# A change to a kernel

A Trainium2 kernel in raw Bass. Each change is traced through the code before it is run; then its result is given, and at the end why.

## The inputs

From the reference program:

~~~python
kernel_name = 'mk_conv_preact_d4_conv_nchw16_02b452'
~~~

The reference program's inputs, by name, type and shape:

~~~text
x: float32 [4, 16, 512, 512]
L0_conv_blk1_w1: float32 [1, 3, 5, 5]
L0_conv_blk1_b1: float32 [1]
L0_conv_blk1_w2: float32 [1, 3, 5, 5]
L0_conv_blk1_b2: float32 [1]
L0_conv_blk1_w3: float32 [1, 3, 5, 5]
L0_conv_blk1_b3: float32 [1]
L0_conv_blk1_a: float32 []
L0_conv_blk1_b: float32 []
L0_conv_blk1_c: float32 []
L0_conv_blk2_w1: float32 [1, 3, 5, 5]
L0_conv_blk2_b1: float32 [1]
L0_conv_blk2_w2: float32 [1, 3, 5, 5]
L0_conv_blk2_b2: float32 [1]
L0_conv_blk2_w3: float32 [1, 3, 5, 5]
L0_conv_blk2_b3: float32 [1]
L0_conv_blk2_a: float32 []
L0_conv_blk2_b: float32 []
L0_conv_blk2_c: float32 []
L1_conv_weight_int8: float32 [16, 16, 3, 3]
L1_conv_scale_weight: float32 [16]
L1_conv_bias: float32 [16]
L3_conv_w_real: float32 [16, 16, 3, 3]
L3_conv_w_imag: float32 [16, 16, 3, 3]
L3_conv_b_real: float32 [16]
L3_conv_b_imag: float32 [16]
~~~

## The kernel

This version passes the check below. Parts that the changes do not touch are left out, as marked.

~~~python
from contextlib import ExitStack
from dataclasses import dataclass
import numpy as np
import concourse.bass as bass
from concourse import mybir
F32 = mybir.dt.float32
F16 = mybir.dt.float16
ALU = mybir.AluOpType
ACT = mybir.ActivationFunctionType
AX = mybir.AxisListType
NB, NC, NH, NW = 4, 16, 512, 512
PAD = 8
# ... lines 13 to 16 left out
DX = [-8, -4, -2, -1, 0, 1, 2, 4, 8]
GS = 32.0
YS = 1024.0
WS = 1024.0
NPIX = 2 * NH * NW
MAGIC = 12582912.0
def split16(a):
    hi = a.astype(np.float16)
    return hi, (a - hi.astype(np.float64)).astype(np.float16)
def constants():
# ... lines 27 to 30 left out
        h8, s = ((1, 0), (0, 0), (1, 1), (0, 1))[row // 8 + 1]
        v8 = row + 8 * h8 - 16 * s
        return 8 * (2 * v8 + chan % 2) + 4 * s + 2 * h8 + chan // 2
    sel = np.zeros((27, 3, 32, 128), np.float32)
    for var, bk in enumerate((0, 8, 31)):
        for v in range(16):
            for m in range(2):
# ... lines 38 to 49 stand in the diff
    th = 2 * np.pi / NW
    for p in range(128):
        r, ch = p // 16, p % 16
        rep[ch, p] = 1
        pt[p, r] = 1
        pt[p, 8 + ch // 2] = 1
        pt[p, 16 + ch // 2] = 64 * 512.0 / NPIX
# ... lines 57 to 64 left out
    hs = 8 * np.arange(64)[None, :] + (np.arange(128) // 16)[:, None]
    chs = np.stack([np.cos(th * hs), np.sin(th * hs)], 1).astype(np.float32)
    c["chs"] = np.stack([chs, np.roll(chs, 64, 0)], 1)
    w = np.arange(NW)
    wp = np.stack([w[0::2], w[1::2]])
    c["cs"] = np.stack([np.cos(th * wp), np.sin(th * wp)]).astype(np.float32)
    n = np.arange(NW)
    kern = np.zeros(NW)
    for j in range(1, NW // 2):
        kern += 2.0 / NW * np.sin(th * j * n)
    kern[0::2] = 0
    hil = np.zeros((128, 2, 2, 260))
    for pi in range(2):
        for k in range(2):
            win = 2 * (128 * k + np.arange(128)) + pi
            wout = 2 * np.arange(256) + 1 - pi
            hil[:, pi, k, :256] = WS * kern[(wout[None, :] - win[:, None]) % NW]
            hil[:, pi, k, 256] = WS / NW * np.sin(th * win)
            hil[:, pi, k, 257] = WS * 2 / NW
            hil[:, pi, k, 258] = -WS / NW * np.cos(th * win)
            hil[:, pi, k, 259] = -WS / NW * np.sin(th * win)
    c["hil"] = np.stack(split16(hil), 1)
    phi = np.zeros((48, 64, 128))
    for o in range(16):
        for r in range(8):
            hh = 8 * np.arange(64) + r
            phi[o, :, r * 16 + o] = -16
            phi[16 + o, :, r * 16 + o] = -16 * np.cos(th * hh)
            phi[32 + o, :, r * 16 + o] = -16 * np.sin(th * hh)
    hi, lo = split16(phi)
    c["phi"] = np.concatenate([hi, hi, lo[16:48]])
    c["id16"] = np.eye(128, dtype=np.float16)
    c["id32"] = np.eye(128, dtype=np.float32)
    c["band"] = (np.abs(np.arange(144)[None, :] - 8 - np.arange(128)[:, None]) <= 8).astype(np.float16)
# ... lines 99 to 111 left out
        self.sem, self.n = sem, 0
# ... lines 113 to 116 left out
def dram(t, off, ap):
    return bass.AP(tensor=t.tensor, offset=t.offset + off, ap=ap)
def over(t, dims):
    return bass.AP(tensor=t.tensor, offset=t.offset, ap=[list(t.ap[0])] + dims)
# ... lines 121 to 134 left out
        sb = self.sb
        self.ones = sb(top, "ones", [128, 128], F32)
        self.pt = sb(top, "pt", [128, 64], F32)
        self.cscale = sb(top, "cscale", [128, 2], F32)
        self.cbias = sb(top, "cbias", [128, 2], F32)
# ... lines 140 to 153 left out
    def sb(self, ctx, name, shape, dt):
        return ctx.enter_context(self.nc.sbuf_tensor(name, shape, dt))
    def ps(self, ctx, name, shape, dt=F32):
        return ctx.enter_context(self.nc.psum_tensor(name, shape, dt))
    def sem(self, name):
        return self.top.enter_context(self.nc.semaphore(name))
# ... lines 160 to 162 left out
        self.sem = sem
# ... lines 164 to 166 left out
    def step(self, v, ins):
        self.tick(ins)
        v.wait_ge(self.sem, self.tick.n)
        return self.tick.n
# ... lines 171 to 179 left out
def root_step(s, ch_sem, at, s_root, ve, sq):
    s.wait_ge(ch_sem, at)
    s.activation(sq, ve, ACT.Sqrt).then_inc(s_root, 1)
def inverse(v, ch, s_root, n_root, tot, c2, col):
    at = ch.step(v, v.tensor_scalar(c2[:, 1:2], tot, 1e-30, None, ALU.max))
    v.wait_ge(s_root, n_root)
    ch.step(v, v.reciprocal(c2[:, 3:4], c2[:, 2:3]))
    ch.step(v, v.tensor_scalar(col[:, 0:1], c2[:, 3:4], WS, None, ALU.mult))
    ch.step(v, v.reciprocal(col[:, 1:2], col[:, 0:1]))
    return at
def spread_v(v, ch, K, mv, psum, n, s_pe, base):
# ... lines 191 to 193 left out
    ch.step(v, v.tensor_tensor(d, mv[:, :, 0], K.mean[:, 0:n], ALU.subtract))
    ch.step(v, v.tensor_tensor(d, d, d, ALU.mult))
    marks.append(ch.step(v, v.tensor_tensor(d, d, mv[:, :, 1], ALU.add)))
# ... lines 197 to 199 left out
def spread_p(p, ch_sem, marks, K, mv, psum, n, s_pe):
    p.wait_ge(ch_sem, marks[0])
    p.matmul(psum[:, 0:n], K.ones[:, :], mv[:, :, 0], start=True, stop=True).then_inc(s_pe, 1)
    p.wait_ge(ch_sem, marks[1])
    p.matmul(psum[:, 0:n], K.ones[:, :], K.f_t[0][:, 0:n], start=True, stop=True).then_inc(s_pe, 1)
def own(v, ch, K, dst, tab, tmp):
# ... lines 206 to 209 left out
    ch.step(v, v.tensor_reduce(dst, tv, AX.X, ALU.add))
def layer0(K):
    nc, a, k, top = K.nc, K.a, K.k, K.top
    sb, ps, sem = K.sb, K.ps, K.sem
    xs, ys, x, x1 = K.xs, K.ys, K.x, K.x1
    f_t, rstd, ones, pt = K.f_t, K.rstd, K.ones, K.pt
    cscale, cbias, wq, swq, gm, vm, sv, blhs = K.cscale, K.cbias, K.wq, K.swq, K.gm, K.vm, K.sv, K.blhs
    NU = NB * 16
    NG = 8 * NB
    with ExitStack() as ctx:
        xin = [sb(ctx, f"a_x{i}", [128, 2, 2048], F32) for i in range(2)]
        h = sb(ctx, "a_hl", [128, 8, 2, PW], F16)
        wc = [sb(ctx, f"wc{i}", [128, 2, 2, 3, 9, 32], F16) for i in range(2)]
# ... lines 223 to 235 left out
        tt_ = [sb(ctx, f"c_t{i}", [128, 512], F32) for i in range(3)]
        chs = sb(ctx, "w_chs", [128, 2, 2, 64], F32)
        mw = [sb(ctx, f"w_mw{i}", [128, 2, n], F32) for i, n in enumerate((48, 80))]
        mwh = [sb(ctx, f"w_mwh{i}", [128, 2, n], F16) for i, n in enumerate((48, 80))]
        wt = [sb(ctx, f"w_wt{i}", [128, 1792], F16) for i in range(2)]
        yt = [sb(ctx, f"c_y{i}", [128, 4, 2, PW], F16) for i in range(2)]
# ... lines 242 to 256 stand in the diff
        pp = ps(ctx, "c_p", [128, 4, 512])
        pq = ap[:, 16:512]
        w_ld, w_p, w_rt, w13_ld, w13_p, w13_rt, a_v = (sem(n) for n in ("w0_ld", "w0_p", "w0_rt", "w13_ld", "w13_p", "w13_rt", "a_v"))
        a_ld = [sem(f"a_ld{i}") for i in range(2)]
        a_sd, a_bn, a_p, a_rt, a_g, a_hi, a_lo, a_pad, w_sw = (sem("a_" + n) for n in ("sd", "bn", "p", "rt", "g", "hi", "lo", "pad", "sw"))
        c_ld = [sem(f"c_ld{i}") for i in range(2)]
        c_yd = [sem(f"c_yd{i}") for i in range(2)]
# ... lines 264 to 270 stand in the diff
        def place(u):
            blk, r = divmod(u, NU)
            b, q = divmod(r, 16)
            return blk, b, q // 2, q % 2
        def stage_of(u, g):
            nxt, half = (u + 1) // 2 + 2, u % 2
            return (nxt, (g + 2) % 4) if nxt < NG and g // 2 == half else (None, None)
        def rows(t, u, m, row, chan):
            blk, b, p, half = place(u)
            return dram(t, b * NC * NH * NW + (2 * p + m) * chan + 256 * half * row, [[row, 64], [64 * row, 4], [1, NW]])
        def pair(b, g, slot=0, bk=0):
            return ((b * 9 + g) * 16 * 2 + slot) * CP + bk * RW
        def n_xs(i):
            return 16 * sum(2 + (r % 8 in (0, 7)) for r in range(i))
        def n_ys(u):
            return 16 * sum(8 + 4 * (place(r)[2] in (0, 7)) for r in range(u % 2, u, 2))
        def n_win(u):
            return 32 * sum(1 + (place(r)[2] == 0) for r in range(u % 2, u + 1, 2))
        def table_of(u):
            return u - 8 if 0 <= u - 8 < 64 else None
        def xwin(u):
            return xin[u % 2][:, 0, :].rearrange("p (g w) -> p g w", w=NW)
# ... lines 293 to 298 stand in the diff
        with nc.Block() as block:
            @block.vector
            def _(v):
                def v0(i):
                    v.wait_ge(a_ld[i % 2], 128 * (i // 2 + 1))
                    for j in range(8):
                        v.bn_stats(ast[:, j, :], xin[i % 2][:, j // 4, 512 * (j % 4):512 * (j % 4) + 512]).then_inc(a_bn, 1)
                    v.wait_ge(a_bn, 8 * (i + 1))
                    mark["m", i] = ch.step(v, v.bn_aggr(am[:, 0, :], ast[:, :, :].rearrange("p a b -> p (a b)")))
                def v1(i):
                    v.wait_ge(a_p, 2 * i + 1)
                    ch.step(v, v.tensor_scalar(amm[:, 0:1], ap[:, 0:1], 1.0 / 128, None, ALU.mult))
                    ch.step(v, v.tensor_tensor(d0, am[:, :, 0], amm[:, 0:1], ALU.subtract))
                    mark["d", i] = ch.step(v, v.scalar_tensor_tensor(d0, d0, d0, am[:, :, 1], ALU.mult, ALU.add))
                def v2(i):
                    v.wait_ge(a_p, 2 * i + 2)
                    ch.step(v, v.tensor_scalar(f_t[1][:, 0:1], ap[:, 1:2], 1.0 / 128, None, ALU.mult))
                    mark["rt", i] = root(v, ch, a_rt, i + 1, ve, sq, r0, t0, f_t[1][:, 0:1], rstd[:, 0:1], EPS5)
                    ch.step(v, v.tensor_scalar(amm[:, 1:2], rstd[:, 0:1], GS, None, ALU.mult))
                    xv = xin[i % 2][:, :, :].rearrange("p c n -> p (c n)")
                    v.tensor_scalar(xv, xv, amm[:, 0:1], amm[:, 1:2], ALU.subtract, ALU.mult).then_inc(a_g, 1)
                    v.wait_ge(a_g, i + 1)
                def v3(i):
                    xr, (hi, lo) = views(i)
                    v.wait_ge(a_hi, i + 1)
# ... lines 324 to 352 stand in the diff
                    return ch.step(v, v.tensor_tensor(o, i0, i1, op))
                def ts(o, i0, s, op=ALU.mult, s2=None, op2=None):
                    if op2 is None:
                        return ch.step(v, v.tensor_scalar(o, i0, s, s2, op))
                    return ch.step(v, v.tensor_scalar(o, i0, s, s2, op, op2))
                def six(u_r, u_i, outs):
                    ts(outs[0], u_r[:, :, 1], 1.0)
                    ts(outs[1], u_i[:, :, 1], -1.0)
                    tt(outs[2], u_r[:, :, 0], u_r[:, :, 2], ALU.add)
                    tt(outs[3], u_i[:, :, 0], u_i[:, :, 2], ALU.add)
                    ts(outs[3], outs[3], -1.0)
                    tt(outs[4], u_i[:, :, 0], u_i[:, :, 2], ALU.subtract)
                    tt(outs[5], u_r[:, :, 0], u_r[:, :, 2], ALU.subtract)
                def channel_weights():
# ... lines 367 to 371 left out
                    for ro in range(8):
                        for ky in range(3):
                            ri = ro + ky - 1
                            if 0 <= ri < 8:
                                dst = qf[:, :, 16 * ro:16 * ro + 16]
                                ch.step(v, v.scalar_tensor_tensor(dst, rq[:, ky], pt[:, ri:ri + 1], dst, ALU.mult, ALU.add))
                    ch.step(v, v.tensor_copy(wq[:, 0], qf[:, :, :]))
                    ch.step(v, v.tensor_tensor(wq[:, 1], qf[:, :, :], wq[:, 0], ALU.subtract))
                    ch.step(v, v.memset(qf[:, :, :], 0.0))
                    for s_, to, ky in ((0, 0, 0), (1, 112, 2)):
                        q0, q2 = qf[:, 0, to:to + 16], qf[:, 1, to:to + 16]
                        ts(q0, rq[:, ky, 0], pt[:, 40 + s_:41 + s_])
                        ch.step(v, v.scalar_tensor_tensor(q0, rq[:, ky, 1], pt[:, 42 + s_:43 + s_], q0, ALU.mult, ALU.add))
                        ts(q2, rq[:, ky, 2], pt[:, 40 + s_:41 + s_])
                    ch.step(v, v.tensor_copy(K.whq[:, 0], qf[:, 0:2]))
                    ch.step(v, v.tensor_tensor(K.whq[:, 1], qf[:, 0:2], K.whq[:, 0], ALU.subtract))
                    ts(ur[:, 0], rr[:, 1], 1.0)
                    tt(ur[:, 1], rr[:, 0], rr[:, 2], ALU.add)
                    tt(ur[:, 2], rj[:, 0], rj[:, 2], ALU.subtract)
                    ts(ui[:, 0], rj[:, 1], 1.0)
                    tt(ui[:, 1], rj[:, 0], rj[:, 2], ALU.add)
                    tt(ui[:, 2], rr[:, 2], rr[:, 0], ALU.subtract)
# ... lines 394 to 397 left out
                    mark["g3"] = ch.step(v, v.tensor_reduce(c2b[:, 0:1], tfb[:, :], AX.X, ALU.add))
                def scaled_weights():
# ... lines 400 to 419 left out
                    tt(vm[:, 1], vf[:, :, :], vm[:, 0], ALU.subtract)
                    ts(blhs[:, :], blhs[:, :], sv[0:2, 0:1], ALU.mult, GS, ALU.mult)
                    ts(sv[:, 1:2], sv[:, 1:2], 1.0 / GS)
                    v.wait_ge(w_c, 16)
                def table(ht, z):
# ... lines 425 to 428 left out
                    v.scalar_tensor_tensor(m0, src[1], chs[:, z, 0, ht:ht + 1], src[0], ALU.mult, ALU.add).then_inc(w_f, 1)
                    v.wait_ge(w_f, w0 + 1)
                    v.scalar_tensor_tensor(m1, src[2], chs[:, z, 1, ht:ht + 1], m0, ALU.mult, ALU.add).then_inc(w_f, 1)
                    v.wait_ge(w_f, w0 + 2)
                    if ht:
                        v.wait_ge(w_t, 6 * (ht - 1) + 2 + 4 * z)
                    v.tensor_copy(mwh[z][:, 0], mw[z][:, 1]).then_inc(w_f, 1)
                    v.wait_ge(w_f, w0 + 3)
                    v.tensor_tensor(mwh[z][:, 1], mw[z][:, 1], mwh[z][:, 0], ALU.subtract).then_inc(w_f, 1)
                def halves(u, g):
                    n = 4 * u + g
                    y, tl = yt[u % 2], tt_[n % 3]
                    hi, lo = y[:, g, 0, PAD:PAD + NW], y[:, g, 1, PAD:PAD + NW]
# ... lines 442 to 444 left out
                    v.tensor_scalar(hi, tl[:, :], YS, None, ALU.mult).then_inc(c_hi, 1)
                    v.wait_ge(c_hi, n + 1)
                    v.scalar_tensor_tensor(lo, tl[:, :], YS, hi, ALU.mult, ALU.subtract).then_inc(c_lo, 1)
                def total(u, g):
                    blk, b, p, half = place(u)
# ... lines 450 to 453 left out
                    v.tensor_tensor(xw[:, g, :], tl[:, :], xw[:, g, :], ALU.add).then_inc(c_lo, 1)
# ... lines 455 to 458 left out
                def extremes(u):
                    blk, b, p, half = place(u)
                    r = u - NU
                    flat = xwin(u).rearrange("p g w -> p (g w)")
                    v.tensor_reduce(K.x1max[:, r:r + 1], flat, AX.X, ALU.max).then_inc(c_mm, 1)
                    v.tensor_reduce(K.x1min[:, r:r + 1], flat, AX.X, ALU.min).then_inc(c_mm, 1)
                    if half == 1:
                        v.wait_ge(c_bn, 4 * (r + 1))
                        v.bn_aggr(K.mv1[:, r // 2, :], st[:, :, :].rearrange("p a b -> p (a b)")).then_inc(c_ag, 1)
# ... lines 468 to 479 stand in the diff
                    for g in range(4):
                        i, s = stage_of(u, g)
                        if i is not None:
                            (v0, v1, v2, v3)[s](i)
                        if (u, g) == (2, 3):
                            channel_weights()
# ... lines 486 to 489 left out
                        if table_of(u) is not None and g % 2 == 0:
                            table(table_of(u), g // 2)
                        (total if blk else halves)(u, g)
                    if blk:
                        extremes(u)
            @block.tensor
            def _(p):
                def p0(i):
                    p.wait_ge(a_v, mark["m", i])
                    p.matmul(ap[:, 0:1], ones[:, :], am[:, :, 0], start=True, stop=True).then_inc(a_p, 1)
                def p1_(i):
                    p.wait_ge(a_v, mark["d", i])
                    p.matmul(ap[:, 1:2], ones[:, :], d0, start=True, stop=True).then_inc(a_p, 1)
                def products(u, g):
                    blk, b, pr, half = place(u)
                    n = 4 * u + g
                    pg, buf, wu = pp[:, n % 4, :], win[half], wc[pr % 2]
# ... lines 507 to 512 left out
                    for di, dx in enumerate(DX):
                        for z, (wl, xl) in enumerate(((0, 0), (0, 1), (1, 0))):
                            for j in range(4):
                                bk = 4 * g + j
                                var = 0 if (half, bk) == (0, 0) else (2 if (half, bk) == (1, 15) else 1)
                                t = p.matmul(
                                    pg[32 * j:32 * j + 32, :], wu[:, blk, wl, var, di, :],
                                    buf[:, bk, xl * PW + PAD + dx:xl * PW + PAD + dx + NW],
# ... lines 521 to 542 stand in the diff
                for u in range(2 * NU):
                    for g in range(4):
                        i, s = stage_of(u, g)
                        products(u, g)
                        if s == 0:
                            p0(i)
                        if s == 1:
                            p1_(i)
                        if (u, g) == (2, 2):
                            p.wait_ge(w13_ld, 160)
                            p.wait_ge(a_v, mark["v", 2])
                            p.matmul(pq[:, 0:432], rep[:, :], w16[:, :, :].rearrange("p j n -> p (j n)"), start=True, stop=True).then_inc(w13_p, 1)
                        if (u, g) == (3, 1):
                            p.wait_ge(a_v, mark["g3"])
                            p.wait_ge(a_v, mark["v", 3])
                            p.matmul(pq[:, 0:1], ones[:, :], c2b[:, 0:1], start=True, stop=True).then_inc(w13_p, 1)
            @block.scalar
            def _(s):
                def hi(i):
# ... lines 562 to 565 left out
                    s.activation(hi_, xr, ACT.Copy).then_inc(a_hi, 1)
                def evict(u, g):
                    blk, b, _, half = place(u)
                    n = 4 * u + g
                    s.wait_ge(c_pe, n + 1)
                    if n >= 3:
# ... lines 572 to 583 stand in the diff
                        i, st_ = stage_of(u, g)
                        if st_ == 2:
                            root_step(s, a_v, mark["rt", i], a_rt, ve, sq)
                        if (u, g) == (4, 3):
                            root_step(s, a_v, mark["sv"], w13_rt, c2b[:, 1:2], c2b[:, 2:3])
                        evict(u, g)
                        if st_ == 2:
                            hi(i)
            @block.gpsimd
            def _(q):
                def mirror(i):
                    hv = h[:, :, :, :].rearrange("p r l w -> p (r l) w")
                    q.wait_ge(a_lo, i + 1)
                    for to, fr in pads:
                        q.tensor_copy(hv[:, :, to], hv[:, :, fr]).then_inc(a_pad, 1)
                def table(ht, z):
                    wx = wt[ht % 2][:, 384 * z:384 * z + 384].rearrange("p (l f r o) -> p l f r o", l=2, f=3, o=16)
                    mt = wt[ht % 2][:, 768:1792].rearrange("p (l f r o) -> p l f r o", l=2, f=4, o=16)
                    q.wait_ge(w_f, 8 * ht + 4 * z + 4)
                    if ht >= 2 and z == 0:
                        q.wait_ge(w_td[ht % 2], 16 * (ht // 2))
                    for l in range(2):
                        row = over(pt[:, 28:32], [[0, 3], [1, 4], [0, 16]])
                        if z == 0:
                            q.tensor_tensor(wx[:, l], over(mwh[0][:, l, :], [[16, 3], [0, 4], [1, 16]]), row, ALU.mult).then_inc(w_t, 1)
                            continue
                        q.tensor_tensor(wx[:, l], over(mwh[1][:, l, :], [[32, 3], [0, 4], [1, 16]]), row, ALU.mult).then_inc(w_t, 1)
                        q.tensor_tensor(mt[:, l], over(mwh[1][:, l, 16:80], [[16, 4], [0, 8], [1, 16]]),
                                        over(pt[:, 32:40], [[0, 4], [1, 8], [0, 16]]), ALU.mult).then_inc(w_t, 1)
                mirror(0)
                mirror(1)
                for u in range(2 * NU):
                    for g in range(4):
# ... lines 617 to 619 left out
                        if table_of(u) is not None and g % 2 == 0:
                            table(table_of(u), g // 2)
                    if u < NU:
                        hv = yt[u % 2][:, :, :, :].rearrange("p r l w -> p (r l) w")
                        q.wait_ge(c_lo, 4 * u + 4)
                        for to, fr in pads:
                            q.tensor_copy(hv[:, :, to], hv[:, :, fr]).then_inc(c_pad, 1)
            @block.sync
            def _(e):
                def load_x(i):
                    b, g = divmod(i, 8)
                    if i >= 2:
                        e.wait_ge(a_lo, i - 1)
                    for c, r in ((c, r) for c in range(2) for r in range(4)):
                        e.dma_start(xin[i % 2][:, c, NW * r:NW * r + NW],
                                    dram(x, ((b * NC + 2 * g + c) * NH + 16 * r) * NW, [[NW, 16], [64 * NW, 8], [1, NW]])).then_inc(a_ld[i % 2], 16)
                def store_xs(i):
                    b, g = divmod(i, 8)
                    e.wait_ge(a_pad, 2 * (i + 1))
                    for c, gp, slot in [(0, g, 1), (1, g + 1, 0)] + [(1, 0, 0)] * (g == 0) + [(0, 8, 1)] * (g == 7):
                        e.dma_start(dram(xs, pair(b, gp, slot), [[VP, 16], [4 * RW, 8], [1, 4 * RW]]),
                                    h[:, 4 * c:4 * c + 4].rearrange("p r l w -> p (r l w)")).then_inc(a_sd, 16)
                def load(u):
                    blk, b, p, half = place(u)
# ... lines 644 to 650 stand in the diff
                        e.wait_ge(c_yd[0], n_ys(r))
                        e.wait_ge(c_yd[1], n_ys(r + 1))
                    else:
                        e.wait_ge(a_sd, n_xs(8 * b + min(7, p + 1) + 1))
                    for gp in (0, 1) if p == 0 else (p + 1,):
                        for h8 in range(2):
                            e.dma_start(win[half][gp % 2 + 2 * h8:128:4].rearrange("p k w -> p (k w)"),
                                        dram(src, pair(b, gp, 0, 16 * half) + h8 * (8 * VP - RW), [[CP, 16], [RW, 2], [1, 16 * RW]])).then_inc(c_ld[half], 16)
# ... lines 659 to 667 left out
                def store_y(u):
                    blk, b, p, half = place(u)
                    e.wait_ge(c_pad, 2 * (u + 1))
                    for j in (0, 2, 1, 3):
                        y = yt[u % 2][32 * j:32 * j + 32].rearrange("p r l w -> p r (l w)")
                        for m, gp, slot in [(0, p, 1), (1, p + 1, 0)] + [(1, 0, 0)] * (p == 0) + [(0, 8, 1)] * (p == 7):
                            e.dma_start(dram(ys, pair(b, gp, slot, 16 * half + j), [[VP, 16], [4 * RW, 4], [1, RW]]), y[m::2]).then_inc(c_yd[u % 2], 16)
                def store_x1(u):
                    e.wait_ge(c_lo, 4 * u + 4)
                    blk, b, p, half = place(u)
                    for m, z in ((m, z) for m in range(2) for z in range(2)):
# ... lines 679 to 692 stand in the diff
                e.dma_start(w16[:, 0, :].rearrange("i (o t) -> i o t", o=16), a["L1_conv_weight_int8"].rearrange("o i y x -> i o (y x)")).then_inc(w13_ld, 16)
                for j, nm in ((1, "L3_conv_w_real"), (2, "L3_conv_w_imag")):
                    e.dma_start(w16[:, j, :], a[nm].rearrange("i o y x -> i (o y x)")).then_inc(w13_ld, 16)
                for nm, j in (("L1_conv_scale_weight", 0), ("L1_conv_bias", 1)):
                    e.dma_start(swq[:, j:j + 1], dram(a[nm], 0, [[0, 8], [1, 16], [1, 1]])).then_inc(w13_ld, 16)
                e.dma_start(K.bf[:, :], dram(a["L1_conv_bias"], 0, [[0, 128], [1, 16]])).then_inc(w13_ld, 16)
                e.dma_start(chs[:, :, :, :], k["chs"]).then_inc(w_c, 16)
                e.wait_ge(a_v, mark["blhs"])
                for j, nm in enumerate(("L3_conv_b_real", "L3_conv_b_imag")):
                    e.dma_start(blhs[j:j + 1, 0:16], a[nm].rearrange("(p n) -> p n", p=1)).then_inc(w13_ld, 16)
# ... lines 703 to 711 stand in the diff
                for u in range(2 * NU):
                    blk, b, p, half = place(u)
                    nxt = (u + 1) // 2 + 2
                    for g in range(4):
                        i, s = stage_of(u, g)
                        if s == 3:
# ... lines 718 to 722 left out
                    if blk:
# ... lines 724 to 726 left out
                    if table_of(u) is not None:
                        ht = table_of(u)
                        e.wait_ge(w_t, 6 * (ht + 1))
                        e.dma_start(K.wtab[ht], wt[ht % 2][:, :]).then_inc(w_td[ht % 2], 16)
                    if half == 0 and nxt + 2 < NG:
                        load_x(nxt + 2)
# ... lines 733 to 735 left out
def layer1(K, F):
    nc, k = K.nc, K.k
    sb, ps, sem = K.sb, K.ps, K.sem
    f_t, rstd, mean, ones, pt = K.f_t, K.rstd, K.mean, K.ones, K.pt
# ... lines 740 to 743 left out
    with ExitStack() as ctx:
# ... lines 745 to 755 left out
        p1 = pp[:, 0, :]
        xin = [sb(ctx, f"d_x{i}", [128, 4, NW], F32) for i in range(NXD)]
        tq = [sb(ctx, f"d_t{i}", [128, 4, NW], F32) for i in range(NR)]
        qt = [sb(ctx, f"d_q{i}", [128, 4, NW + 2], F16) for i in range(NQ)]
        hq = [sb(ctx, f"d_h{i}", [128, 2, NW + 2], F16) for i in range(3)]
        sx = sb(ctx, "d_sx", [128, 4, NW], F32)
        sq_ = sb(ctx, "d_sq", [128, 4, NW + 2], F16)
# ... lines 763 to 771 left out
        ch = Chain(d_v)
        mark = {}
        with nc.Block() as block:
            @block.vector
            def _(v):
                def close(n):
# ... lines 778 to 780 left out
                    v.scalar_tensor_tensor(xj, pp[:, 4 * (i % 2) + j, :], sm[:, 3:4], xj, ALU.mult, ALU.add).then_inc(d_x, 1)
# ... lines 782 to 858 left out
            def _(p):
# ... lines 860 to 883 left out
                p.transpose(p1[0:64, 0:128], mx[:, :, :].rearrange("p a b -> p (a b)"), id32[:, :]).then_inc(d_p, 1)
                p.wait_ge(d_v, mark["mxd"])
                p.matmul(p1[:, 0:64], ones[0:64, :], mxd[:, :], start=True, stop=True).then_inc(d_p, 1)
# ... lines 887 to 890 left out
                for m in ("own1", "own2"):
                    p.wait_ge(d_v, mark[m])
                    p.matmul(p1[:, 0:32], ones[:, :], f_t[0][:, 0:32], start=True, stop=True).then_inc(d_p, 1)
            @block.scalar
            def _(s):
                def seam():
                    s.wait_ge(d_sl, 128)
                    s.wait_ge(d_v, mark["seam"])
                    s.activation(sx[:, :, :], sx[:, :, :], ACT.Identity, bias=qv[:, 1:2], scale=qv[:, 0:1]).then_inc(d_sn, 1)
# ... lines 900 to 902 left out
                    s.activation(sq_[:, :, 1:NW + 1], sx[:, :, :], ACT.Identity, bias=down[:, 0:1]).then_inc(d_sc, 1)
                def scale_in(i):
# ... lines 905 to 908 left out
                    s.activation(tq[i % NR][:, :, :], xin[i % NXD][:, :, :], ACT.Identity, bias=qb[:, b:b + 1], scale=qr[:, b:b + 1]).then_inc(d_n, 1)
# ... lines 910 to 934 left out
            def _(q):
# ... lines 936 to 944 left out
            def _(e):
# ... lines 946 to 956 left out
                def load_seams():
                    e.wait_ge(d_z, 1)
                    for b in range(NB):
                        for s_, row, j in ((0, 127, 1), (1, 0, 0)):
                            e.dma_start(sx[32 * b + 16 * s_:32 * b + 16 * s_ + 16, j:j + 3, :].rearrange("p a w -> p (a w)"),
                                        dram(K.x1[b], (row * NC * 4 + s_) * NW, [[4 * NW, 16], [1, 3 * NW]])).then_inc(d_sl, 16)
                def halo(i):
# ... lines 964 to 976 left out
                    for z in range(2):
                        for t in range(2):
                            for s_, src in enumerate((above, below)):
                                p0 = 64 * z + 32 * t + 16 * s_
# ... lines 981 to 986 left out
                e.dma_start(F.cs[:, :, :, :], dram(k["cs"], 0, [[0, 128], [1, 1024]])).then_inc(F.sem, 16)
# ... lines 988 to 1000 left out
def layer2(K):
    nc, k = K.nc, K.k
    sb, ps, sem = K.sb, K.ps, K.sem
# ... lines 1004 to 1007 left out
    with ExitStack() as ctx:
# ... lines 1009 to 1014 left out
        v0 = [sb(ctx, f"e_v0{i}", [128, NW], F32) for i in range(2)]
# ... lines 1016 to 1019 left out
        pv = ps(ctx, "e_pv", [128, 4, 512])
# ... lines 1021 to 1024 left out
        e_c, e_v, e_p, e_rt, e_g, e_hi, e_lo, e_pv, e_vh, e_v0, e_v0l, e_vl, e_po, e_x, e_bn, e_ag, e_pm, e_mo = (
            sem("e_" + n) for n in ("c", "v", "p", "rt", "g", "hi", "lo", "pv", "vh", "v0", "v0l", "vl", "po", "x", "bn", "ag", "pm", "mo"))
        ch = Chain(e_v)
        mark = {}
        def cols(j):
            return max(0, 128 * j - 8), min(512, 128 * j + 136)
        with nc.Block() as block:
            @block.vector
            def _(v):
                def first(i):
                    for wb in range(1, 4):
                        n = 4 * i + wb
                        v.wait_ge(e_vh, n + 1)
                        v.scalar_tensor_tensor(vl[i % 2][:, 1, wb, :], pv[:, wb, :], 1.0 / 17, vl[i % 2][:, 0, wb, :], ALU.mult, ALU.subtract).then_inc(e_vl, 1)
                def second(i):
                    xi, s = xin[i % NXE], st[i % 2]
                    for hb in range(4):
                        n = 4 * i + hb
                        v.wait_ge(e_po, n + 1)
                        v.scalar_tensor_tensor(xi[:, hb, :], po[:, n % 3, :], 1.0 / (17 * GS), xi[:, hb, :], ALU.mult, ALU.add).then_inc(e_x, 1)
# ... lines 1045 to 1053 left out
                v3, v2 = nb[:, :].rearrange("p (b c) -> p b c", c=NC), nb[:, :].rearrange("p (t c) -> p t c", c=2)
# ... lines 1055 to 1079 left out
            def _(p):
# ... lines 1081 to 1130 left out
            def _(s):
                def prepare(i):
# ... lines 1133 to 1138 left out
                    s.activation(g[:, :, :], xi[:, :, :], ACT.Identity, bias=nb[:, i:i + 1], scale=rstd[:, t_:t_ + 1]).then_inc(e_g, 1)
# ... lines 1140 to 1142 left out
                    s.activation(h[:, 0], g[:, :, :], ACT.Copy).then_inc(e_hi, 1)
                def first(i):
                    for wb in range(4):
# ... lines 1146 to 1149 left out
                        s.activation(vl[i % 2][:, 0, wb, :], pv[:, wb, :], ACT.Copy, scale=1.0 / 17).then_inc(e_vh, 1)
                        if wb == 0:
                            if i >= 2:
                                s.wait_ge(e_v0l, i - 1)
                            s.activation(v0[i % 2][:, :], pv[:, 0, :], ACT.Copy, scale=1.0 / 17).then_inc(e_v0, 1)
                def third(i):
# ... lines 1156 to 1158 left out
                    s.activation(mo[i % 2][:, :], pm[:, :], ACT.Copy).then_inc(e_mo, 1)
# ... lines 1160 to 1171 left out
            def _(q):
                def prepare(i):
                    h = hl[i % 3]
                    q.wait_ge(e_hi, i + 1)
                    q.tensor_tensor(h[:, 1], gt[i % 2][:, :, :], h[:, 0], ALU.subtract).then_inc(e_lo, 1)
                prepare(0)
                prepare(1)
                for z in range(NI):
                    q.wait_ge(e_v0, z + 1)
                    q.tensor_tensor(vl[z % 2][:, 1, 0, :], v0[z % 2][:, :], vl[z % 2][:, 0, 0, :], ALU.subtract).then_inc(e_v0l, 1)
# ... lines 1182 to 1184 left out
            def _(e):
# ... lines 1186 to 1214 left out
def layer3(K, F):
    nc, k, out = K.nc, K.k, K.out
    sb, ps, sem = K.sb, K.ps, K.sem
# ... lines 1218 to 1223 left out
    with ExitStack() as ctx:
        fm = sb(ctx, "f_m", [128, 2, 4], F32)
        fr = sb(ctx, "f_r", [128, 2, 4], F32)
# ... lines 1227 to 1253 left out
        ch = Chain(f_v)
        mark = {}
# ... lines 1256 to 1272 left out
        with nc.Block() as block:
            @block.vector
            def _(v):
                def sums(i):
                    xi = part(i, 0)
                    v.wait_ge(sl[i], 64)
                    for z in range(1, 4):
                        if z > 1:
                            v.wait_ge(f_sum, 3 * i + z - 1)
                        v.tensor_tensor(xi[0:48, :], xi[0:48, :], part(i, z)[0:48, :], ALU.add).then_inc(f_sum, 1)
                def low(i):
                    n, h = item(i)[2], place(i)[0]
                    v.wait_ge(f_hi, i + 1)
                    v.tensor_tensor(h[0:n, 1, :, 0:256], par(gt[i % 3][0:n, :]), h[0:n, 0, :, 0:256], ALU.subtract).then_inc(f_lo, 1)
                def q_low(i):
                    n, qq = item(i)[2], place(i)[1]
                    v.wait_ge(f_qh, i + 1)
                    v.scalar_tensor_tensor(qq[0:n, 1], qp[0:n, :, 0:260], 1.0 / WS, qq[0:n, 0], ALU.mult, ALU.subtract).then_inc(f_ql, 1)
# ... lines 1291 to 1305 left out
                def finish(i):
# ... lines 1307 to 1309 left out
                    if is_sum:
                        av = a0[0:n].rearrange("p a i -> p (a i)")
                        v.wait_ge(f_y0, 2 * (i + 1))
                        v.tensor_tensor(a0[0:n], a0[0:n], a1[0:n], ALU.add).then_inc(f_os, 1)
# ... lines 1314 to 1318 left out
                        v.scalar_tensor_tensor(et[:, b % 2, :], av, 1.0 / 16, es[0:48, b, :], ALU.mult, ALU.subtract).then_inc(f_os, 1)
                    else:
                        v.wait_ge(f_ax, i - NB + 1)
                        v.tensor_tensor(par(xi[:, :]), a1[:, :, :], a0[:, :, :], ALU.add).then_inc(f_o, 1)
# ... lines 1323 to 1349 left out
            def _(p):
# ... lines 1351 to 1466 left out
            def _(s):
                def normal(i):
# ... lines 1469 to 1476 left out
                    s.activation(gt[i % 3][0:n, :], source(i)[0:n, :], ACT.Identity,
                                 bias=fm[0:n, v, b:b + 1], scale=fr[0:n, v, b:b + 1]).then_inc(f_g, 1)
                def high(i):
# ... lines 1480 to 1483 left out
                    s.activation(h[0:n, 0, :, 0:256], par(gt[i % 3][0:n, :]), ACT.Copy).then_inc(f_hi, 1)
                def turn(i):
# ... lines 1486 to 1491 left out
                    if i < NB:
                        s.activation(Tv[:, :, 0:n], tv[:, :, 0:n], ACT.Copy).then_inc(f_gt, 1)
                    else:
                        s.activation(Tv.rearrange("p z (h n) -> p z h n", h=2), tv.rearrange("p z (h n) -> p z h n", h=2)[:, :, 1::-1], ACT.Copy).then_inc(f_gt, 1)
                def hilbert(i):
# ... lines 1497 to 1500 left out
                    s.activation(qq[0:n, 0], qp[0:n, :, 0:260], ACT.Copy, scale=1.0 / WS).then_inc(f_qh, 1)
                def correct(s_):
# ... lines 1503 to 1508 left out
                    s.activation(k_[0:n, :, 0:6], kv, ACT.Copy).then_inc(f_k, 1)
                    if s_:
                        s.activation(k_[0:n, :, 6:8], kv[:, :, 2:4], ACT.Identity, bias=K.swq[:, 1:2], scale=inv(NB * s_)).then_inc(f_k, 1)
                    else:
                        s.activation(k_[0:n, :, 6:8], kv[:, :, 2:4], ACT.Identity, scale=inv(0)).then_inc(f_k, 1)
                def mix(i):
# ... lines 1515 to 1518 left out
                    for z in range(2):
                        s.activation(y0[i % 3][0:n, z], P[0:n, 0, 256 * z:256 * z + 256], ACT.Identity,
                                     bias=k_[0:n, 6 + z:7 + z], scale=inv(i)).then_inc(f_y0, 1)
# ... lines 1522 to 1540 left out
            def _(q):
                def add_x(i):
                    q.wait_ge(f_y0, 2 * (i + 1))
                    q.tensor_tensor(y0[i % 3][:, :, :], y0[i % 3][:, :, :], par(xin[i % NXF][:, :]), ALU.add).then_inc(f_ax, 1)
                def add_waves(i):
# ... lines 1546 to 1548 left out
                    q.tensor_tensor(t1[i % 3][0:n], t1[i % 3][0:n], t2[i % 2][0:n], ALU.add).then_inc(f_aw, 1)
# ... lines 1550 to 1556 left out
            def _(e):
                def load(i):
                    b, ht, n, is_sum = item(i)
                    if is_sum:
                        if b >= 2:
                            e.wait_ge(f_g, b - 1)
                        for z in range(4):
                            e.dma_start(part(b, z)[0:48, :], dram(mom[b, z], 0, [[NW, 48], [1, NW]])).then_inc(sl[b], 16)
# ... lines 1565 to 1569 left out
                    e.dma_start(xin[i % NXF][:, :], dram(x3[b], 512 * (ht % 16) * NW + ht // 16 * NW, [[4 * NW, 128], [1, NW]])).then_inc(io[i % NXF], 16)
# ... lines 1571 to 1628 left out
    for group, aps, pre in ((inputs, a, "in_"), (constants(), k, "const_")):
# ... lines 1630 to 1639 left out
~~~

## The check

Each version is built for the chip and then run in the instruction-level simulator with its race detector on. The run must end, and the outputs must be finite and agree with the reference within bounds. A version can fail by a data race, a semaphore race, a deadlock, NaN or inf, wrong values, a read of memory that it has not written, or a refusal by the build. The simulator fills memory that was never written with NaN and refuses most reads of bytes that still belong to an earlier tile.

## Change 1, to the kernel above

~~~diff
--- before.py
+++ after.py
@@ -38,12 +38,18 @@
                 for kc in range(3):
                     for i, dy in enumerate(DX):
                         sel[kc * 9 + i, var, v * 2 + m, slot(refl(16 * bk + v + dy) - 16 * bk, m + kc)] += 1
-    c["sel"] = sel
-    emb = np.zeros((15, 3, 27), np.float32)
+    three = np.zeros((96, 3, 32, 128), np.float16)
+    tri = np.zeros((96, 3), np.float32)
+    for z in range(3):
+        three[32 * z:32 * z + 27] = sel
+        tri[32 * z:32 * z + 32, z] = 1
+    c["sel"] = three
+    c["tri"] = tri
+    emb = np.zeros((15, 3, 96), np.float32)
     for d in range(3):
         for kc in range(3):
             for ky in range(5):
-                emb[kc * 5 + ky, d, kc * 9 + DX.index((1 << d) * (ky - 2))] = 1
+                emb[kc * 5 + ky, d, kc * 9 + DX.index((1 << d) * (ky - 2)) + 32 * np.arange(3)] = 1
     c["emb"] = emb
     rep = np.zeros((16, 128), np.float32)
     pt = np.zeros((128, 64), np.float32)
@@ -242,15 +248,17 @@
         st = sb(ctx, "c_st", [128, 8, 6], F32)
         win = [sb(ctx, "c_w0", [128, 16, RW], F16)]
         with ExitStack() as inner:
-            sel = sb(inner, "sel", [27, 3, 32, 128], F32)
-            emb = sb(inner, "emb", [15, 3, 27], F32)
+            sel = sb(inner, "sel", [96, 3, 32, 128], F16)
+            emb = sb(inner, "emb", [15, 3, 96], F32)
+            tri = sb(inner, "tri", [96, 3], F32)
             wd = sb(inner, "wd", [15, 2, 3, 5], F32)
             we = sb(inner, "we", [15, 2, 3, 9], F32)
             pv = sb(inner, "pv", [128, 2, 8], F32)
-            cc = sb(inner, "cc", [27, 2, 9], F32)
-            c2 = sb(inner, "c2", [128, 16], F32)
+            cc = sb(inner, "cc", [96, 2, 9], F32)
+            cp = sb(inner, "cp", [96, 3, 2, 9], F16)
+            cch = sb(inner, "cch", [96, 18], F16)
+            c2 = sb(inner, "c2", [128, 32], F32)
             s0 = sb(inner, "s0", [128, 2, 2], F32)
-            tf = sb(inner, "tf", [128, 3, 9, 32], F32)
             p1 = ps(inner, "p1", [128, 512])
             p3 = ps(inner, "p3", [128, 3, 2, 512])
         win.append(sb(ctx, "c_w1", [128, 16, RW], F16))
@@ -264,7 +272,7 @@
         c_xd = [sem(f"c_xd{i}") for i in range(2)]
         c_1d = [sem(f"c_1d{i}") for i in range(2)]
         c_pe, c_act, c_hi, c_lo, c_pad, c_bn, c_mm, c_ag = (sem("c_" + n) for n in ("pe", "act", "hi", "lo", "pad", "bn", "mm", "ag"))
-        w_c, w_f, w_t = (sem("w_" + n) for n in ("c", "f", "t"))
+        w_c, w_f, w_t, w_sel, w_hi = (sem("w_" + n) for n in ("c", "f", "t", "sel", "hi"))
         w_td = [sem(f"w_td{i}") for i in range(2)]
         ch = Chain(a_v)
         mark = {}
@@ -293,6 +301,10 @@
         def views(i):
             xr = xin[i % 2][:, :, :].rearrange("p c (r w) -> p c r w", w=NW)
             return xr, [h[:, :, l, PAD:PAD + NW].rearrange("p (c r) w -> p c r w", c=2) for l in range(2)]
+        def wide(blk, z, var):
+            if z is None:
+                return p3[:, var, :, 0:288].rearrange("p h (c b d) -> p b d h c", b=2, d=9)[:, blk]
+            return wc[0][:, blk, z, var].rearrange("p d (h c) -> p d h c", h=2)
         pads = [(slice(0, PAD), slice(2 * PAD, PAD, -1)), (slice(PAD + NW, PW), slice(PW - PAD - 2, PW - 2 * PAD - 2, -1))]
         d0 = f_t[0][:, 0:1]
         ve, sq, r0, t0 = (z[:, 0:1] for z in f_t[2:6])
@@ -324,29 +336,42 @@
                     v.tensor_tensor(lo, xr, hi, ALU.subtract).then_inc(a_lo, 1)
                 def taps():
                     v.wait_ge(w_ld, 320)
+                    for d, runs in enumerate([[(2, 0, 5)], [(1, 0, 2), (4, 2, 1), (6, 3, 2)], [(0, 0, 2), (4, 2, 1), (7, 3, 2)]]):
+                        for to, fr, n in runs:
+                            mark["we"] = ch.step(v, v.tensor_tensor(
+                                we[:, :, d, to:to + n], wd[:, :, d, fr:fr + n], over(pv[0:15, :, d:d + 1], [[6, 2], [0, n]]), ALU.mult))
+                def square():
+                    v.wait_ge(w_p, 1)
+                    ch.step(v, v.tensor_copy(cc[:, :, :].rearrange("p b d -> p (b d)"), p1[0:96, 0:18]))
+                    sq_ = c2[0:27, 8:26].rearrange("p (b d) -> p b d", b=2)
+                    ch.step(v, v.tensor_tensor(sq_, cc[0:27], cc[0:27], ALU.mult))
+                    mark["sum"] = ch.step(v, v.tensor_reduce(c2[0:27, 0:2], sq_, AX.X, ALU.add))
+                def pieces():
+                    v.wait_ge(w_p, 2)
+                    mark["w"] = ch.step(v, v.tensor_scalar(c2[:, 2:4], p1[:, 32:34], 1e-30, None, ALU.max))
+                    v.wait_ge(w_rt, 1)
+                    ch.step(v, v.reciprocal(c2[:, 6:8], c2[:, 4:6]))
+                    ch.step(v, v.tensor_scalar(s0[:, 0, :], c2[:, 6:8], WS, None, ALU.mult))
+                    ch.step(v, v.tensor_tensor(cc[:, :, :], cc[:, :, :], over(s0[0:96, 0, :], [[1, 2], [0, 9]]), ALU.mult))
+                    for z in range(3):
+                        ch.step(v, v.tensor_copy(cp[:, z], cc[:, :, :]))
+                        if z < 2:
+                            ch.step(v, v.tensor_tensor(cc[:, :, :], cc[:, :, :], cp[:, z], ALU.subtract))
+                    c18 = cch[:, :].rearrange("p (b d) -> p b d", b=2)
+                    ch.step(v, v.tensor_scalar(c18, cp[:, 0], tri[:, 0:1], None, ALU.mult))
+                    for z in (1, 2):
+                        mark["cch"] = ch.step(v, v.scalar_tensor_tensor(c18, cp[:, z], tri[:, z:z + 1], c18, ALU.mult, ALU.add))
+                def norms():
+                    ch.step(v, v.reciprocal(s0[:, 1, :], s0[:, 0, :]))
+                    for blk, scale in enumerate((GS, YS)):
+                        ch.step(v, v.tensor_scalar(cscale[:, blk:blk + 1], s0[:, 1, blk:blk + 1], 1.0 / scale, None, ALU.mult))
+                    c6 = c2[:, 8:14].rearrange("p (b d) -> p b d", b=2)
+                    ch.step(v, v.tensor_tensor(c6, pv[:, :, 0:3], pv[:, :, 3:6], ALU.mult))
+                    ch.step(v, v.tensor_reduce(cbias[:, :], c6, AX.X, ALU.add))
                     for blk in range(2):
-                        for d, runs in enumerate([[(2, 0, 5)], [(1, 0, 2), (4, 2, 1), (6, 3, 2)], [(0, 0, 2), (4, 2, 1), (7, 3, 2)]]):
-                            for to, fr, n in runs:
-                                mark["we"] = ch.step(v, v.tensor_scalar(
-                                    we[:, blk, d, to:to + n], wd[:, blk, d, fr:fr + n], pv[0:15, blk, d:d + 1], None, ALU.mult))
-                    v.wait_ge(w_p, 1)
-                    mark["cc"] = ch.step(v, v.tensor_copy(cc[:, :, :].rearrange("p b d -> p (b d)"), p1[0:27, 0:18]))
-                def norms():
-                    for blk in range(2):
-                        ch.step(v, v.tensor_tensor(c2[0:27, 4:13], cc[:, blk, :], cc[:, blk, :], ALU.mult))
-                        mark["sum"] = ch.step(v, v.tensor_reduce(c2[0:27, 13 + blk:14 + blk], c2[0:27, 4:13], AX.X, ALU.add))
-                    v.wait_ge(w_p, 3)
-                    for blk in range(2):
-                        mark["w", blk] = inverse(v, ch, w_rt, blk + 1, p1[:, 32 + blk:33 + blk], c2, s0[:, blk, :])
-                        ch.step(v, v.tensor_scalar(cscale[:, blk:blk + 1], s0[:, blk, 1:2], 1.0 / (GS if blk == 0 else YS), None, ALU.mult))
-                        ch.step(v, v.tensor_tensor(c2[:, 4:7], pv[:, blk, 0:3], pv[:, blk, 3:6], ALU.mult))
-                        ch.step(v, v.tensor_reduce(cbias[:, blk:blk + 1], c2[:, 4:7], AX.X, ALU.add))
+                        v.wait_ge(w_hi, 3 * blk + 3)
                         for var in range(3):
-                            ch.step(v, v.tensor_scalar(
-                                tf[:, var].rearrange("p d (h c) -> p d h c", h=2),
-                                p3[:, var, :, 0:288].rearrange("p h (c b d) -> p b d h c", b=2, d=9)[:, blk], s0[:, blk, 0:1], None, ALU.mult))
-                        ch.step(v, v.tensor_copy(wc[0][:, blk, 0], tf[:, :, :, :]))
-                        mark["wc"] = ch.step(v, v.tensor_tensor(wc[0][:, blk, 1], tf[:, :, :, :], wc[0][:, blk, 0], ALU.subtract))
+                            mark["wc"] = ch.step(v, v.tensor_tensor(*(wide(blk, z, var) for z in (1, None, 0)), ALU.subtract))
                 rr = rp[:, 1, :].rearrange("p (o y x) -> p y o x", y=3, x=3)
                 rj = rp[:, 2, :].rearrange("p (o y x) -> p y o x", y=3, x=3)
                 def tt(o, i0, i1, op):
@@ -468,12 +493,16 @@
                 ch.step(v, v.memset(ones[:, :], 1.0))
                 ch.step(v, v.memset(we[:, :, :, :], 0.0))
                 mark["blhs"] = ch.step(v, v.memset(blhs[:, :], 0.0))
-                v0(0), v1(0)
+                v0(0)
                 taps()
-                v2(0), v3(0)
-                v0(1), v1(1), v2(1)
+                v1(0)
+                square()
+                v2(0)
+                v0(1), v1(1)
+                pieces()
+                v3(0)
+                v2(1), v3(1)
                 norms()
-                v3(1)
                 v0(2), v1(2)
                 for u in range(2 * NU):
                     blk, b, p, half = place(u)
@@ -521,22 +550,23 @@
                                     start=(di == 0 and z == 0), stop=(di == 8 and z == 2), tile_position=(0, 32 * j))
                     t.then_inc(c_pe, 1)
                 p0(0)
-                p1_(0)
                 p.wait_ge(w_ld, 320)
                 p.wait_ge(a_v, mark["we"])
                 for d in range(3):
-                    t = p.matmul(p1[0:27, 0:18], emb[:, d, :], we[:, :, d, :], start=d == 0, stop=d == 2)
+                    t = p.matmul(p1[0:96, 0:18], emb[:, d, :], we[:, :, d, :], start=d == 0, stop=d == 2)
                 t.then_inc(w_p, 1)
-                p.wait_ge(a_v, mark["cc"])
+                p1_(0)
+                p.wait_ge(a_v, mark["sum"])
+                p.matmul(p1[:, 32:34], ones[0:27, :], c2[0:27, 0:2], start=True, stop=True).then_inc(w_p, 1)
+                p0(1)
+                p1_(1)
+                p.wait_ge(w_sel, 16)
+                p.wait_ge(a_v, mark["cch"])
                 for var in range(3):
                     for col in range(32):
                         t = p.matmul(p3[:, var, col // 16, 18 * (col % 16):18 * (col % 16) + 18], sel[:, var, col, :],
-                                     cc[:, :, :].rearrange("p b d -> p (b d)"), start=True, stop=True)
+                                     cch[:, :], start=True, stop=True)
                 t.then_inc(w_p, 1)
-                p0(1)
-                p1_(1)
-                p.wait_ge(a_v, mark["sum"])
-                p.matmul(p1[:, 32:34], ones[0:27, :], c2[0:27, 13:15], start=True, stop=True).then_inc(w_p, 1)
                 p0(2)
                 p1_(2)
                 p.wait_ge(a_v, mark["wc"])
@@ -572,12 +602,24 @@
                         s.wait_ge(c_lo, n - 2)
                     s.activation(tt_[n % 3][:, :], pp[:, n % 4, :], ACT.Tanh,
                                  bias=cbias[:, blk:blk + 1], scale=cscale[:, blk:blk + 1]).then_inc(c_act, 1)
+                for blk in range(2):
+                    pre = f"L0_conv_blk{blk + 1}_"
+                    for d, nm in enumerate("abc"):
+                        s.dma_start(wd[:, blk, d, :], a[f"{pre}w{d + 1}"].rearrange("a k y x -> (a k y) x")).then_inc(w_ld, 16)
+                        s.dma_start(pv[:, blk, d:d + 1], dram(a[pre + nm], 0, [[0, 128], [1, 1]])).then_inc(w_ld, 16)
+                        s.dma_start(pv[:, blk, 3 + d:4 + d], dram(a[f"{pre}b{d + 1}"], 0, [[0, 128], [1, 1]])).then_inc(w_ld, 16)
+                s.dma_start(emb[:, :, :], k["emb"]).then_inc(w_ld, 16)
+                s.dma_start(tri[:, :], k["tri"]).then_inc(w_ld, 16)
+                s.dma_start(sel[:, :, :, :], k["sel"]).then_inc(w_sel, 16)
                 root_step(s, a_v, mark["rt", 0], a_rt, ve, sq)
                 hi(0)
+                root_step(s, a_v, mark["w"], w_rt, c2[:, 2:4], c2[:, 4:6])
                 root_step(s, a_v, mark["rt", 1], a_rt, ve, sq)
                 hi(1)
+                s.wait_ge(w_p, 3)
                 for blk in range(2):
-                    root_step(s, a_v, mark["w", blk], w_rt, c2[:, 1:2], c2[:, 2:3])
+                    for var in range(3):
+                        s.activation(wide(blk, 0, var), wide(blk, None, var), ACT.Copy).then_inc(w_hi, 1)
                 s.wait_ge(a_v, mark["wc"])
                 for u in range(2 * NU):
                     for g in range(4):
@@ -644,7 +686,7 @@
                     src = ys if blk else xs
                     if u >= 2:
                         e.wait_ge(c_pe, 4 * (u - 1))
-                    else:
+                    elif u == 1:
                         e.wait_ge(a_v, mark["wc"])
                     if blk:
                         r = 16 * b + 2 * min(7, p + 1) + 2
@@ -679,14 +721,6 @@
                         e.dma_start(dram(x1[b], (2 * p + m) * 4 * NW + (2 * half + z) * NW, [[4 * NC * NW, 64], [64 * 4 * NC * NW, 2], [1, NW]]),
                                     xwin(u)[m::2, 2 * z:2 * z + 2]).then_inc(c_1d[u % 2], 16)
                 load_x(0)
-                for blk in range(2):
-                    pre = f"L0_conv_blk{blk + 1}_"
-                    for d, nm in enumerate("abc"):
-                        e.dma_start(wd[:, blk, d, :], a[f"{pre}w{d + 1}"].rearrange("a k y x -> (a k y) x")).then_inc(w_ld, 16)
-                        e.dma_start(pv[:, blk, d:d + 1], dram(a[pre + nm], 0, [[0, 128], [1, 1]])).then_inc(w_ld, 16)
-                        e.dma_start(pv[:, blk, 3 + d:4 + d], dram(a[f"{pre}b{d + 1}"], 0, [[0, 128], [1, 1]])).then_inc(w_ld, 16)
-                e.dma_start(emb[:, :, :], k["emb"]).then_inc(w_ld, 16)
-                e.dma_start(sel[:, :, :, :], k["sel"]).then_inc(w_ld, 16)
                 load_x(1)
                 e.dma_start(rep[:, :], k["rep"]).then_inc(w13_ld, 16)
                 e.dma_start(pt[:, :], k["pt"]).then_inc(w13_ld, 16)
@@ -703,9 +737,9 @@
                 store_xs(0)
                 load_x(2)
                 store_xs(1)
-                load_x(3)
                 load(0)
                 load(1)
+                load_x(3)
                 for q in range(2):
                     e.dma_start(wc[1][q:128:2].rearrange("p a b v d c -> p (a b v d c)"),
                                 wc[0][1 - q:128:2].rearrange("p a b v d c -> p (a b v d c)")).then_inc(w_sw, 16)
~~~

### Trace

1. The hunks in order.
 - Constants: `sel` becomes fp16 [96,3,32,128], with three copies at rows 0, 32 and 64. `tri` [96,3] is new. `emb` widens to 96 columns.
 - Buffers: `sel`, `emb` and `cc` get 96 rows. `tri`, `cp` and `cch` are new, `c2` is 32 wide, `tf` goes. `pv` stays `[128, 2, 8]`.
 - Semaphores: `w_sel` and `w_hi`.
 - `wide` gives views of `p3` and `wc[0]`.
 - Vector: `taps` is rewritten, `square` and `pieces` are added, `norms` is rewritten, and the call order changes.
 - Tensor: new order, and the selection matmul is fp16 with K=96.
 - Scalar: parameter DMAs, one root for both blocks, six copies from `p3`.
 - Sync: `load(0)` loses its wait on `mark["wc"]`, the parameter DMAs leave, `load_x(3)` moves down.

2. Constants. The emb index `kc * 9 + DX.index(...) + 32 * np.arange(3)` reaches at most 18+8+64=90, below 96. Rows 27..31 of each group are zero in `three` and in `emb`. The matmul into `p1[0:96, 0:18]` has M=96, so every row of `cc` gets a value. Shapes agree.

3. Space and lifetimes. Per partition `sel` falls from 49152 to 24576 bytes, and `tf` (3456) goes. The new small tiles are far smaller than that, so SBUF use does not grow. `c_w0` is allocated before `inner`, so `load(0)` cannot overwrite `sel` or its neighbours. `c_w1` comes after `inner` is closed, and `load(1)` has u=1, so `elif u == 1` keeps the wait on `mark["wc"]`. The swap DMA of `wc[0]` follows `load(1)` on the same sync stream and is covered by that wait.

4. DMA counts. Two blocks × three letters × three DMAs is 18. With `emb` and `tri` that makes 20, and 20×16=320 meets `w_ld, 320`. `sel` has its own `w_sel`, awaited at 16 before the selection matmuls. The count agrees.

5. Deadlock? Vector runs v0(0), taps, v1(0), square, v2(0), v0(1), v1(1), pieces, v3(0), v2(1), v3(1), norms. Tensor gives p0(0) (a_p 1), emb (w_p 1), p1_(0) (a_p 2), sums (w_p 2), p0(1), p1_(1), then selection (w_p 3). v1(0) needs a_p 1, square needs w_p 1, v2(0) needs a_p 2, v1(1) needs a_p 3, pieces needs w_p 2, and v2(1) needs a_p 4. Each is produced by instructions whose own waits lie earlier on the vector stream. Scalar's order rt0, hi(0), w, rt1, hi(1) matches the marks. On sync, `store_xs(1)` needs v3(1), which precedes norms, so `load(1)` waiting on `wc` closes no cycle. The waits inside `hi` are left out.

6. `taps`, the multiply. The old line took `pv[0:15, blk, d:d + 1]` as a per-partition scalar. The new line is `over(pv[0:15, :, d:d + 1], [[6, 2], [0, n]])`. Does a step of 6 reach block 1? `over` keeps `t.offset` and the partition step and replaces the other dims, counted in elements (compare `[[1, 2], [0, 9]]` on `s0`). The tile is `[128, 2, 8]`, so `pv[:, 1, d]` sits at element 8+d of the row. The access names elements d and 6+d.

7. Who writes elements 6, 7 and 8? The DMAs write `pv[:, blk, d:d + 1]` and `pv[:, blk, 3 + d:4 + d]` for d=0..2. That is elements 0..5 for block 0 and 8..13 for block 1. Elements 6 and 7 have no writer in the printed code: no memset of `pv` appears, and `norms` only reads `pv[:, :, 0:3]` and `pv[:, :, 3:6]`.
 - First trip, d=0, run (2,0,5): block 0 reads element 0, block 1 reads element 6, never written.
 - Middle trip, d=1: block 1 reads element 7, never written.
 - Last trip, d=2: block 1 reads element 8, which is `a` of block 1 instead of `c`.
 The very first instruction of the loop therefore reads unwritten bytes on every schedule. Could an earlier tile have filled them? `inner` belongs to the first layer and is allocated afresh, and nothing earlier in the printed code uses those bytes as another tile.

8. Consequence. NaN fills `we[:, 1, 0, 2:7]`, and the emb matmul carries it into `p1` columns 9..17. `square`, both roots' inputs and block 1's `cc` follow. The clamp in `pieces` acts only on the norm and the scaling multiplies the already spoiled `cc`, so block 1's weights would not be finite even if the read were let through.

9. Rest of the vector work. `c2` slices stay disjoint: 0:2 sums, 2:4 clamp, 4:6 root, 6:8 reciprocal, 8:26 squares. `s0[:, 0, :]` holds both scales and `s0[:, 1, :]` their inverses, matching `cscale`. Three fp16 pieces masked by `tri` and summed through K=96 rebuild the fp32 value closely. `p3 - hi` goes to the low slot in the right order.

10. PSUM. `norms` lets vector read `p3` for block 0 at `w_hi` 3 while scalar may still copy block 1 from the same banks. The Trainium skill's PSUM page counts a ScalarE read against a VectorE read of one bank and quadrant as a collision. Nothing orders these two; `v3(1)` probably delays vector past scalar's copies, so this is a possible fault, later than step 7. `pp` reuses those banks only after `mark["wc"]`, which follows all six copies.

11. Weighing. The step of 6 over rows of 8 is met at the first instruction of `taps`, is certain, and precedes the unordered bank reads in `norms`. The forecast is a read of never-written memory in `pv`; if the read itself is not refused, it would surface as NaN.

Verdict before the run: it reads memory that it has not written, or goes out of bounds (chance of passing: 3 in 100).

### Result

The version read memory that it had not written, or went out of bounds.

~~~text
RuntimeError: Attempt to read data for sbuf tensor pv (id: 65) accessed memory that's partially uninitialized
~~~

## Trying a fix

Steps 6 and 7 found this fault: the refused tensor `pv` is the one whose block step in `taps` is 6, where rows of `[128, 2, 8]` need 8. The message prints no element numbers; its id 65 only names the tensor. No other printed `over` repeats the slip.

~~~diff
--- before.py
+++ after.py
@@ -340,5 +340,5 @@
                         for to, fr, n in runs:
                             mark["we"] = ch.step(v, v.tensor_tensor(
-                                we[:, :, d, to:to + n], wd[:, :, d, fr:fr + n], over(pv[0:15, :, d:d + 1], [[6, 2], [0, n]]), ALU.mult))
+                                we[:, :, d, to:to + n], wd[:, :, d, fr:fr + n], over(pv[0:15, :, d:d + 1], [[8, 2], [0, n]]), ALU.mult))
                 def square():
                     v.wait_ge(w_p, 1)
~~~

With step 8 the access names elements d and 8+d, both loaded before `w_ld` reaches 320, and each block gets its own factor. No count or space changes. What remains is what the first fault hid: the unordered bank reads of `p3` by scalar and vector in `norms`, the waits left out of `hi`, and the accuracy of three fp16 pieces. These look sound or unlikely to be flagged, so a pass is likely. Chance of passing: 88 in 100.

The patched version failed with a data race.

~~~text
PsumBankConflict: PSUM bank conflict (core 0): DVE READ(p3) and the earlier Activation READ(p3) both use PSUM bank 2, partitions 0-31, and nothing orders them: the earlier instruction is Activation instruction #30 and engine DVE is only synchronized with Activation instructions through #29. Two engines may not access one 2048-byte PSUM bank within the same 32-partition quadrant at the same time, reads included and whether or not their bytes overlap (here partitions 0-127 on Activation and 0-127 on DVE): the bank is one single-ported RAM per partition and the hardware does not arbitrate. On trn2 the NEFF runs to completion and NRT reports TRAINIUM_NC_ERROR_TYPE_PSUM_COLLISION (NRT_EXEC_COMPLETED_WITH_ERR, code 1004), a colliding read can return corrupted data and a colliding Activation or DVE write is mostly dropped; measured for every pairing of a PE write, an Activation read or write and a DVE read or write in one block, clean across quadrants and across banks. Order the two with a semaphore wait, or put them on different banks. (neuron-cc's scheduler fences such pairs, in a pass co
~~~

### A second try, on top of the first

The first fault is gone: `pv` is no longer refused, and the hazard that step 10 described now shows. Counting scalar's printed instructions without waits gives 21 DMAs, two roots and `hi` calls, and the `w` root: 26. Copies from `p3` are then 27 to 32, so #29 is block 0's third and #30 block 1's first, both blocks sharing each `var`'s banks. For block 0 vector waits only for `w_hi` 3, from `3 * blk + 3`, then reads `p3` beside #30. The change set this off by splitting the `p3` reads between two engines. The message is cut after the rule. A repair must order all six copies before vector's first read; the one wait in `norms` does, and serves all three `var` values. Scalar waiting for vector would need another mark.

~~~diff
--- before.py
+++ after.py
@@ -370,5 +370,5 @@
                     ch.step(v, v.tensor_reduce(cbias[:, :], c6, AX.X, ALU.add))
                     for blk in range(2):
-                        v.wait_ge(w_hi, 3 * blk + 3)
+                        v.wait_ge(w_hi, 6)
                         for var in range(3):
                             mark["wc"] = ch.step(v, v.tensor_tensor(*(wide(blk, z, var) for z in (1, None, 0)), ALU.subtract))
~~~

Scalar makes exactly six `w_hi` increments, and its copies wait for `w_p` 3 and for nothing in `norms` or after it, so 6 is reached without a cycle. Every vector read of `p3` then follows every scalar read, and the later `pp` writes still follow `mark["wc"]`. Remaining risks are a fault in later, left-out code and the bounds on values built from three fp16 pieces; both look small. Chance of passing: 88 in 100.

The patched version passed the check.

The run confirms both edits together under the simulator; the patched version was not run on a chip. The wait for 6 cures the collision, since every read of `p3` by vector now follows scalar's six copies. It orders more than the rule needs: waits for 4, 5 and 6 before block 0's three `var` reads would also keep each bank to one engine at a time. So the second try's "must order all six copies before vector's first read" is too strict. The first forecast's "look sound or unlikely to be flagged" was false for these reads. The second cause's 26 takes each `hi` as one instruction, a guess, as its lines 562 to 565 are left out.

## Why change 1 failed

Two rules decide the case. The checker refuses most reads of bytes that nothing wrote, and a hand-built pattern's outer step counts elements of the row, here 8 per block. Before the change `pv[0:15, blk, d:d + 1]` was indexed by block, so the step came from the tile. On a chip (not run) block 1's taps would be scaled by leftover bytes, and for d=2 by element 8, the wrong coefficient: the Trainium skill's SBUF page says later dims are element steps along the partition.

The second fault falls under the rule of the Trainium skill's PSUM page: two engines may not access one bank and quadrant at once, reads included and at any columns. Either a semaphore orders them or they use different banks or quadrants. Before the change vector alone read `p3`, after the selection matmuls had finished, so no second engine could meet it there. On a chip (not run) such reads, where they meet in time, can return wrong data, and the run then ends with an error status.

The trace in hindsight. The forecast was right, and steps 6 and 7 decided it. Step 10's second fault is real: with the first cured, the check reported it. Its remark that `v3(1)` "probably delays vector past scalar's copies" gives no order, since `v3(1)` waits for `a_hi`, which scalar raises before those copies. The patched version waits for all six.

Step 9 slips: "`c2` slices stay disjoint" is false. `c6` is `c2[:, 8:14]`, inside the squares' `c2[0:27, 8:26]`. It is harmless, since the reduce of `sq_` has finished by then.

Step 8's NaN path was not run, and it overstates the spread. Taps 0 and 8 of block 1 come only from d=2, whose element 8 is written, so the NaN columns of `p1` would be 10..16, not 9..17. Block 0's sum has its own column and stays finite, so "both roots' inputs" is false: only block 1's norm would be spoiled. Step 1 also misstates a shape: the `emb` tile is `[15, 3, 96]`, so it keeps 15 rows and gains columns.

To carry over. When per-block scalar operands are merged into one hand-built access pattern, check the outer step against the tile's allocated row (8 here), not the number of entries in use (6), and list which elements have a writer. When PSUM reads are split between two engines, order them wherever they share a bank and a 32-partition quadrant, whichever columns each one needs, or give them different banks.
